# A change to a kernel

A Trainium2 kernel in raw Bass. Each change is traced through the code before it is run; then its result is given, and at the end why.

## The inputs

From the reference program:

~~~python
kernel_name = 'mk_vit_tower_d1_tok_img1024_r4_2e0b2f'
~~~

The reference program's inputs, by name, type and shape:

~~~text
x: float32 [16, 3, 96, 96]
L0_tok_W: float32 [256, 768]
L0_tok_b: float32 [256]
L0_tok_cls_token: float32 [1, 1, 256]
L0_tok_pos_embedding: float32 [1, 37, 256]
L0_attn_wq: float32 [256, 256]
L0_attn_wk: float32 [64, 256]
L0_attn_wv: float32 [64, 256]
L0_attn_wo: float32 [256, 256]
L0_ffn_w_router: float32 [256, 8]
L0_ffn_wi: float32 [8, 256, 1024]
L0_ffn_wo: float32 [8, 1024, 256]
~~~

## The kernel

This version passes the check below. Parts that the changes do not touch are left out, as marked.

~~~python
from contextlib import ExitStack
import numpy as np
import concourse.bass as bass
from concourse import mybir
F32 = mybir.dt.float32
BF16 = mybir.dt.bfloat16
I32 = mybir.dt.int32
U32 = mybir.dt.uint32
ALU = mybir.AluOpType
ACT = mybir.ActivationFunctionType
AX = mybir.AxisListType
P = 128
B, C, IMG, PATCH, D = 16, 3, 96, 16, 256
GRID = IMG // PATCH
S = GRID * GRID + 1
N = B * S
NC = -(-N // P)
LAST = N - (NC - 1) * P
KP = C * PATCH * PATCH // P
KD = D // P
NKV, GS, HD = 4, 4, 16
GT = NKV * S
MS = 2 * S
GV = NKV * (HD + 1)
IG = 2
NG = B // IG
BH = B // 2
HALF = N // 2
E, F, TOPK = 8, 1024, 2
FC = F // P
CAP = 192
CR = CAP // 2
BLOCKS = -(-N // CAP)
EROWS = BLOCKS * CAP
EPS = 1e-5
NEG = -1e30
def most_tiles_over():
    best = np.zeros(N * TOPK + 1, int)
    for _ in range(E):
        nxt = best.copy()
        for extra in range(1, BLOCKS):
            need = CAP * extra + 1
            nxt[need:] = np.maximum(nxt[need:], best[:-need] + extra)
        best = nxt
    return int(best[-1])
OVER = most_tiles_over()
OVER += OVER % 2
T_END = E + OVER
ROWS = E * EROWS + (OVER + 1) * CAP
DW = D + 16
EXTRA = {
    (2, "a"): [("W", 0)], (2, "b"): [("N", 0)], (3, "a"): [("X", 0)], (3, "b"): [("R", 0)],
    (4, "a"): [("K", 0), ("W", 1)], (4, "b"): [("N", 1)], (5, "a"): [("X", 1)], (5, "b"): [("R", 1)],
    (6, "a"): [("W", 2), ("K", 1)], (6, "b"): [("N", 2), ("X", 2)], (7, "a"): [("W", 3), ("R", 2), ("N", 3)],
    (7, "b"): [("W", 4), ("X", 3), ("K", 2), ("R", 3), ("N", 4), ("X", 4), ("K", 3), ("R", 4), ("K", 4)],
}
CHUNK_BANK = [7, 7, 0, 1, 7]
C_IDENT = 0
C_AMASK = C_IDENT + P
C_GMASK = C_AMASK + GT
C_VMASK = C_GMASK + NKV
C_UPPER = C_VMASK + 2 * NKV
C_EXPERT = C_UPPER + P
C_BASE = C_EXPERT + E
C_LIMIT = C_BASE + E
C_TILE = C_LIMIT + BLOCKS - 1
C_END = C_TILE + OVER
def constants():
    c = np.zeros((P, C_END), np.float32)
    p = np.arange(P)
    c[:, C_IDENT:C_IDENT + P] = np.eye(P)
    c[:, C_AMASK:C_AMASK + GT] = np.where(np.arange(GT)[None] % S > p[:, None] % S, NEG, 0.0)
    c[:, C_GMASK:C_GMASK + NKV] = (p[:, None] % (NKV * HD)) // HD == np.arange(NKV)[None]
    for pair in range(2):
        at = C_VMASK + pair * NKV
        c[:, at:at + NKV] = p[:, None] // S + 2 * pair == np.arange(NKV)[None]
    c[:, C_UPPER:C_UPPER + P] = p[:, None] < p[None]
    c[:, C_EXPERT:C_EXPERT + E] = np.arange(E)[None]
    c[:, C_BASE:C_BASE + E] = np.arange(E)[None] * EROWS
    c[:, C_LIMIT:C_LIMIT + BLOCKS - 1] = np.arange(1, BLOCKS)[None] * CAP
    c[:, C_TILE:C_TILE + OVER] = np.arange(OVER)[None]
    return c
def position_rows():
    n = np.arange(N)
    rows = np.zeros((S + 2, N), np.float32)
    for s in range(S):
        rows[s] = n % S == s
    rows[S] = n % S != 0
    rows[S + 1] = n % S == 0
    return rows
def rows_of(c):
    return P if c < NC - 1 else LAST
def images_of(c):
    return -(-(c * P + rows_of(c)) // (IG * S))
def vit_block(nc, patches, w_tok, bias, cls, pos, wq, wk, wv, wo, w_router, wi, w2, consts, pos_rows, out):
    ctx = ExitStack()
    with ctx:
        def sb(name, shape, dt=F32):
            return ctx.enter_context(nc.sbuf_tensor(name, shape, dt))
        def sem(name):
            return ctx.enter_context(nc.semaphore(name))
        rows = nc.dram_tensor("rows", [ROWS, DW], F32, kind="Internal").ap()
        res = nc.dram_tensor("res", [TOPK * N + CAP, D], F32, kind="Internal").ap()
# ... lines 104 to 107 left out
        cst = sb("cst", [P, C_END])
        wq_sb = sb("wq_sb", [P, KD, 2, P])
        wk_sb = sb("wk_sb", [P, KD, 2, NKV * HD])
        wv_sb = sb("wv_sb", [P, KD, NKV * HD])
        wo_sb = sb("wo_sb", [P, 2, D])
        wr_sb = sb("wr_sb", [P, KD, E])
        amask = sb("amask", [P, GT], BF16)
        ident_bf = sb("ident_bf", [P, P], BF16)
        upper_bf = sb("upper_bf", [P, P], BF16)
        ones_bf = sb("ones_bf", [P, P], BF16)
        half = sb("half", [P, 1])
        spare = sb("spare", [CR, 2, DW])
        h = sb("h", [P, NC, D])
        xn = sb("xn", [P, NC, D])
        xr = sb("xr", [P, NC, TOPK, DW])
        xnT = sb("xnT", [P, KD, N])
        stats = sb("stats", [P, NC, 6])
        mv = sb("mv", [P, NC, 2])
        var = sb("var", [P, NC, 2])
        root = sb("root", [P, NC])
        newton = sb("newton", [P, NC])
        rstd = sb("rstd", [P, NC])
        twice = sb("twice", [P, KD, B, 2, S])
        qT = sb("qT", [P, B, 2, S])
        kbd = sb("kbd", [P, B, NKV, S])
        vbd = sb("vbd", [MS, B, 2, NKV, HD + 1])
        top = sb("top", [MS, 2, 2, IG * NKV])
        prob = sb("prob", [MS, 2, 2, IG * NKV, S])
        probT = sb("probT", [MS, IG, 4 * MS])
        rsum = sb("rsum", [MS, 4 * NKV])
        ctxn = sb("ctxn", [MS, IG, 2 * NKV * HD])
        ctxT = sb("ctxT", [P, 2, N])
        best = sb("best", [P, NC, 8])
        best_at = sb("best_at", [P, NC, 8], U32)
        neg_top = sb("neg_top", [P, NC])
        ex = sb("ex", [P, NC, 8])
        den = sb("den", [P, NC])
        gate = sb("gate", [P, NC, TOPK])
        mask = sb("mask", [P, NC, TOPK, E])
        both = sb("both", [P, NC, E], BF16)
        base_bf = sb("base_bf", [1, E], BF16)
        place_k = sb("place_k", [P, NC, TOPK, E])
        slot_f = sb("slot_f", [P, NC, TOPK])
        slot = sb("slot", [P, NC, TOPK], I32)
        beyond = sb("beyond", [1, E, BLOCKS - 1])
        used = sb("used", [1, E])
        end = sb("end", [1, E])
        ended = sb("ended", [1, OVER, E])
        begun = sb("begun", [1, OVER, E])
        o_expert = sb("o_expert", [1, OVER])
        o_block = sb("o_block", [1, OVER])
        o_row = sb("o_row", [1, OVER])
        over_tab = sb("over_tab", [1, 2, OVER], I32)
        over_any = sb("over_any", [1, 1], I32)
        wi_sb = sb("wi_sb", [P, 2, KD, F])
        w2_sb = sb("w2_sb", [P, 2, FC, D])
        x_sb = sb("x_sb", [CR, 2, DW])
        to = sb("to", [CR, 2], I32)
        x_T = sb("x_T", [P, KD, CAP])
        hidT = sb("hidT", [P, FC, CAP])
        yT = sb("yT", [P, KD, CAP])
        y_sb = sb("y_sb", [CR, 2, D])
        picked = sb("picked", [P, NC, TOPK, D])
        ident = cst[:, C_IDENT:C_IDENT + P]
        ps = ctx.enter_context(nc.psum_tensor("ps", [P, 8, 512], F32))
        UP, DOWN, XT, YO = 0, 4, 6, 7
        pos_in = sem("pos_in")
        patch_in = [sem(f"patch_in{i}") for i in range(KP // 2)]
        const_in = sem("const_in")
        attn_in = sem("attn_in")
        wi_in = [sem(f"wi_in{i}") for i in range(2)]
        w2_in = [sem(f"w2_in{i}") for i in range(2)]
        cleared = sem("cleared")
        rows_ready = sem("rows_ready")
        const_ready = sem("const_ready")
        tok_done = sem("tok_done")
        h_ready = sem("h_ready")
        stats_ready = sem("stats_ready")
        root_ready = sem("root_ready")
        xn_ready = sem("xn_ready")
        xnT_done = sem("xnT_done")
        xnT_ready = sem("xnT_ready")
        twice_ready = sem("twice_ready")
        q_done = sem("q_done")
        q_ready = sem("q_ready")
        k_done = sem("k_done")
        k_ready = sem("k_ready")
        v_done = sem("v_done")
        v_ready = sem("v_ready")
        s_done = sem("s_done")
        top_ready = sem("top_ready")
        shifted = sem("shifted")
        p_ready = sem("p_ready")
        pT_done = sem("pT_done")
        pT_ready = sem("pT_ready")
        c_done = sem("c_done")
        rsum_ready = sem("rsum_ready")
        ctxn_ready = sem("ctxn_ready")
        cT_done = sem("cT_done")
        ctxT_ready = sem("ctxT_ready")
        wo_done = sem("wo_done")
        stats2_ready = sem("stats2_ready")
        root2_ready = sem("root2_ready")
        xn2_ready = sem("xn2_ready")
        xn2T_done = sem("xn2T_done")
        xn2T_ready = sem("xn2T_ready")
        logits_done = sem("logits_done")
        neg_ready = sem("neg_ready")
        ex_ready = sem("ex_ready")
        both_ready = sem("both_ready")
        rank_done = sem("rank_done")
        place_ready = sem("place_ready")
        slots_ready = sem("slots_ready")
        over_ready = sem("over_ready")
        scattered = sem("scattered")
        x_in = sem("x_in")
        to_ready = sem("to_ready")
        xT_done = sem("xT_done")
        xT_ready = sem("xT_ready")
        up_done = sem("up_done")
        hid_ready = sem("hid_ready")
        down_done = sem("down_done")
        yT_ready = sem("yT_ready")
        yo_done = sem("yo_done")
        y_ready = sem("y_ready")
        y_out = sem("y_out")
        picked_in = [sem(f"picked_in{c}") for c in range(NC)]
        out_ready = sem("out_ready")
        out_sent = sem("out_sent")
        step = sem("step")
        pool_step = sem("pool_step")
        block = ctx.enter_context(nc.Block())
        def over(eng):
            eng.wait_ge(over_ready, 1)
            return eng.value_load(over_any[0:1, 0:1], min_val=0, max_val=OVER) > 0
        @block.sync
        def _(sp):
            sp.dma_start(pos_rows_sb[:, :], pos_rows).then_inc(pos_in, 16)
            sp.dma_start(pos_sb[0:S, :], pos[0, :, :]).then_inc(pos_in, 16)
            sp.dma_start(pos_sb[S:S + 1, :], bias.rearrange("(a d) -> a d", a=1)).then_inc(pos_in, 16)
            sp.dma_start(pos_sb[S + 1:S + 2, :], cls[0, :, :]).then_inc(pos_in, 16)
            for i in range(KP // 2):
                k = slice(2 * i, 2 * i + 2)
                sp.dma_start(w_tok_sb[:, k, :], w_tok[:, k, :]).then_inc(patch_in[i], 16)
                sp.dma_start(patches_sb[:, k, :], patches[:, k, :]).then_inc(patch_in[i], 16)
            sp.dma_start(cst[:, :], consts).then_inc(const_in, 16)
            for i in range(2):
                sp.dma_start(wk_sb[:, :, i, :], wk).then_inc(attn_in, 16)
            sp.dma_start(wq_sb[:, :, :, :], wq).then_inc(attn_in, 16)
            sp.dma_start(wv_sb[:, :, :], wv).then_inc(attn_in, 16)
            sp.dma_start(wo_sb[:, :, :], wo).then_inc(attn_in, 16)
            sp.dma_start(wr_sb[:, :, :], w_router.rearrange("(k p) e -> p k e", p=P)).then_inc(attn_in, 16)
            sp.wait_ge(cleared, 1)
            sp.dma_start(rows.rearrange("(n p r) d -> p n (r d)", p=CR, r=2),
                         spare[:, :, :].rearrange("p r d -> p (r d)").unsqueeze(1)
                         .to_broadcast([CR, ROWS // CAP, 2 * DW])).then_inc(rows_ready, 16)
            def load_wi(e, i):
                sp.dma_start(wi_sb[:, i, :, :],
                             wi[bass.ds(e, 1), :, :].rearrange("a (k p) f -> p (a k) f", p=P)
                             ).then_inc(wi_in[i], 16)
            def load_w2(e, i):
                sp.dma_start(w2_sb[:, i, :, :].rearrange("p k d -> p (k d)"),
                             w2[bass.ds(e, 1), :, :].rearrange("a (p k) d -> p (a k d)", p=P)
                             ).then_inc(w2_in[i], 16)
            def load_x(row):
                sp.dma_start(x_sb[:, :, :], rows[bass.ds(row, CAP), :].rearrange("(p r) d -> p r d", r=2)
                             ).then_inc(x_in, 16)
            def tile(t, i, next_row, e_after):
                sp.wait_ge(xT_done, t + 1)
                sp.wait_ge(to_ready, t + 1)
                load_x(next_row)
                if e_after is not None:
                    sp.wait_ge(up_done, FC // 2 * (t + 1))
                    load_wi(e_after, i)
                    sp.wait_ge(down_done, t + 1)
                    load_w2(e_after, i)
            for i in range(2):
                load_wi(i, i)
                load_w2(i, i)
            sp.wait_ge(scattered, 16 * TOPK * NC)
            load_x(0)
            with sp.Fori(0, E // 2 - 1) as k:
                for i in range(2):
                    t = 2 * k + i
                    tile(t, i, (t + 1) * EROWS, t + 2)
            tile(E - 2, 0, (E - 1) * EROWS, None)
            with sp.If(over(sp)):
                def expert(t):
                    return sp.value_load(over_tab[0:1, 0, bass.ds(t - E, 1)], min_val=0, max_val=E - 1)
                def row(t):
                    return sp.value_load(over_tab[0:1, 1, bass.ds(t - E, 1)],
                                         min_val=0, max_val=ROWS - CAP)
                sp.wait_ge(xT_done, E)
                sp.wait_ge(to_ready, E)
                load_x(row(E))
                for i in range(2):
                    e = expert(E + i)
                    sp.wait_ge(up_done, FC // 2 * (E - 1 + i))
                    load_wi(e, i)
                    sp.wait_ge(down_done, E - 1 + i)
                    load_w2(e, i)
                with sp.Fori(E // 2, T_END // 2 - 1) as k:
                    for i in range(2):
                        t = 2 * k + i
                        tile(t, i, row(t + 1), expert(t + 2))
                tile(T_END - 2, 0, row(T_END - 1), None)
                sp.wait_ge(y_out, 32 * T_END)
            sp.wait_ge(y_out, 32 * E)
            for c in range(NC):
                n = rows_of(c)
                sp.dma_start(picked[0:n, c, :, :], res[0:TOPK * N, :].rearrange("(j n) d -> n j d", j=TOPK)
                             [c * P:c * P + n, :, :]).then_inc(picked_in[c], 16)
            for c in range(NC):
                n = rows_of(c)
                sp.wait_ge(out_ready, c + 1)
                sp.dma_start(out[c * P:c * P + n, :], h[0:n, c, :]).then_inc(out_sent, 16)
            sp.wait_ge(out_sent, 16 * NC)
        @block.gpsimd
        def _(pool):
            steps = [0]
            def chain(ins):
                steps[0] += 1
                ins.then_inc(pool_step, 1)
                pool.wait_ge(pool_step, steps[0])
            chain(pool.memset(spare[:, :, :], 0.0))
            pool.iota(spare[:, :, D:D + 1].bitcast(I32), [[1, 2], [0, 1]], base=TOPK * N,
                      channel_multiplier=2).then_inc(cleared, 1)
            chain(pool.memset(xr[:, :, :, D:DW], 0.0))
            pool.iota(xr[:, :, :, D:D + 1].bitcast(I32), [[P, NC], [N, TOPK], [0, 1]], base=0,
                      channel_multiplier=1).then_inc(rows_ready, 1)
            chain(pool.memset(half[:, :], -0.5))
            def root_of(c, wanted, ready):
                n = rows_of(c)
                pool.wait_ge(wanted, c + 1)
                pool.tensor_tensor(root[0:n, c:c + 1], var[0:n, c, 0:1], half[0:n, :], ALU.pow).then_inc(ready, 1)
            def scatter(c):
                n = rows_of(c)
                pool.wait_ge(slots_ready, c + 1)
                for j in range(TOPK):
                    pool.indirect_dma_start(
                        out=rows, out_offset=bass.IndirectOffsetOnAxis(ap=slot[0:n, c, j:j + 1], axis=0),
                        in_=xr[0:n, c, j, :], in_offset=None).then_inc(scattered, 16)
            for c in range(NC):
                root_of(c, stats_ready, root_ready)
# ... lines 352 to 361 left out
            def results(t):
                pool.wait_ge(y_ready, t + 1)
                if not (isinstance(t, int) and t == 0):
                    pool.wait_ge(y_out, 32 * t)
                pool.nop(nofuse=True)
                for r in range(2):
                    pool.indirect_dma_start(
                        out=res, out_offset=bass.IndirectOffsetOnAxis(ap=to[:, r:r + 1], axis=0),
                        in_=y_sb[:, r, :], in_offset=None).then_inc(y_out, 16)
            results(0)
            with pool.Fori(1, E) as t:
                results(t)
            with pool.If(over(pool)):
                with pool.Fori(E, T_END) as t:
                    results(t)
        @block.scalar
        def _(act):
            def first_rows(c):
                n = rows_of(c)
                act.wait_ge(tok_done, c + 1)
                act.activation(h[0:n, c, :], ps[0:n, c, 0:D], ACT.Copy).then_inc(h_ready, 1)
            def first_T(c):
                n = rows_of(c)
                act.wait_ge(xnT_done, c + 1)
                act.activation(xnT[:, :, c * P:c * P + n],
                               ps[:, 5 + c % 2, 0:KD * n].rearrange("p (k n) -> p k n", k=KD),
                               ACT.Copy).then_inc(xnT_ready, 1)
            def queries(j):
                for m in range(2):
                    act.wait_ge(q_done, 2 * j + m + 1)
                    act.activation(qT[:, BH * j:BH * j + BH, m, :],
                                   ps[:, (1, 4)[j] + m, 0:HALF].rearrange("p (b s) -> p b s", s=S),
                                   ACT.Copy).then_inc(q_ready, 1)
# ... lines 395 to 406 left out
            def exps(i):
                act.wait_ge(shifted, i + 1)
                act.activation(prob[:, i % 2, :, :, :], prob[:, i % 2, :, :, :], ACT.Exp,
                               scale=HD ** -0.5).then_inc(p_ready, 1)
            def probs_out(i):
                for b in range(IG):
                    act.wait_ge(pT_done, 2 * i + b + 1)
                    act.activation(probT[:, b, :], ps[0:MS, 4 + b, 0:4 * MS], ACT.Copy).then_inc(pT_ready, 1)
            def context_out(i):
                act.wait_ge(cT_done, i + 1)
                act.activation(
                    ctxT[:, :, i * IG * S:(i + 1) * IG * S].rearrange("p m (b s) -> p b m s", s=S),
                    ps[:, 6, IG * 2 * GV:IG * 2 * GV + IG * MS].rearrange("p (b m s) -> p b m s", b=IG, m=2),
                    ACT.Copy).then_inc(ctxT_ready, 1)
            def extra(i, at):
                for stage, c in EXTRA.get((i, at), ()):
                    n = rows_of(c)
                    bank = CHUNK_BANK[c]
                    if stage == "X":
                        act.wait_ge(xn2T_done, c + 1)
                        act.activation(xnT[:, :, c * P:c * P + n],
                                       ps[:, bank, D:D + KD * n].rearrange("p (k n) -> p k n", k=KD),
                                       ACT.Copy).then_inc(xn2T_ready, 1)
                    if stage == "R":
                        act.wait_ge(neg_ready, c + 1)
                        act.activation(ex[0:n, c, :], best[0:n, c, :], ACT.Exp, bias=neg_top[0:n, c:c + 1],
                                       accum_out=den[0:n, c:c + 1]).then_inc(ex_ready, 1)
# ... lines 434 to 444 left out
            def hidden(t):
                for q in range(FC // 2):
                    act.wait_ge(up_done, FC // 2 * t + q + 1)
                    act.activation(hidT[:, 2 * q:2 * q + 2, :],
                                   ps[:, UP + q, 0:2 * CAP].rearrange("p (k n) -> p k n", k=2),
                                   ACT.Gelu_apprx_tanh).then_inc(hid_ready, 1)
            with act.Fori(0, E) as t:
                hidden(t)
            with act.If(over(act)):
                with act.Fori(E, T_END) as t:
                    hidden(t)
        @block.vector
        def _(dve):
            steps = [0]
            def chain(ins):
                steps[0] += 1
                ins.then_inc(step, 1)
                dve.wait_ge(step, steps[0])
            dve.memset(ones_bf[:, :], 1.0).then_inc(const_ready, 1)
            def moments(c, ready):
                n = rows_of(c)
                chain(dve.bn_stats(stats[0:n, c, :], h[0:n, c, :]))
                chain(dve.bn_aggr(mv[0:n, c, :], stats[0:n, c, :]))
                dve.tensor_scalar(var[0:n, c, 0:1], mv[0:n, c, 1:2], EPS, None, ALU.add).then_inc(ready, 1)
                dve.tensor_scalar(var[0:n, c, 1:2], mv[0:n, c, 1:2], EPS, -0.5, ALU.add, ALU.mult).then_inc(step, 1)
                steps[0] += 1
            def normalise(c, wanted, dst, src, ready):
                n = rows_of(c)
                r, w = root[0:n, c:c + 1], newton[0:n, c:c + 1]
                dve.wait_ge(wanted, c + 1)
                dve.wait_ge(step, steps[0])
                chain(dve.tensor_scalar(w, r, var[0:n, c, 1:2], r, ALU.mult, ALU.mult))
                chain(dve.tensor_scalar(rstd[0:n, c:c + 1], w, 1.5, r, ALU.add, ALU.mult))
                dve.tensor_scalar(dst, src, mv[0:n, c, 0:1], rstd[0:n, c:c + 1],
                                  ALU.subtract, ALU.mult).then_inc(ready, 1)
            def doubled(j):
                for i in range(2):
                    dve.tensor_copy(
                        twice[:, :, BH * j:BH * j + BH, i, :],
                        xnT[:, :, j * HALF:(j + 1) * HALF].rearrange("p k (b s) -> p k b s", s=S)
                    ).then_inc(twice_ready, 1)
            def keys(j):
                dve.wait_ge(k_done, j + 1)
                for g in range(NKV):
                    dve.tensor_scalar(kbd[:, BH * j:BH * j + BH, g, :],
                                      ps[:, 3 * j, 0:HALF].rearrange("p (b t) -> p b t", t=S),
                                      cst[:, C_GMASK + g:C_GMASK + g + 1], None, ALU.mult).then_inc(k_ready, 1)
            vmask = cst[0:MS, C_VMASK:C_VMASK + 2 * NKV].rearrange("p (q g) -> p q g", q=2)
            def values(j):
                dve.wait_ge(v_done, j + 1)
                for pair in range(2):
                    dve.tensor_tensor(
                        vbd[:, BH * j:BH * j + BH, pair, :, 0:HD],
                        ps[0:MS, 7 - j, :].rearrange("p (b g d) -> p b g d", g=NKV, d=HD),
                        vmask[:, pair, :].unsqueeze(1).unsqueeze(3).to_broadcast([MS, BH, NKV, HD]),
                        ALU.mult).then_inc(v_ready, 1)
            def first_norm(c):
                n = rows_of(c)
                normalise(c, root_ready, xn[0:n, c, :], h[0:n, c, :], xn_ready)
# ... lines 504 to 525 left out
            def shift(i):
                par = i % 2
                sc = ps[0:MS, 2 * par:2 * par + 2, 0:IG * GT].rearrange("p m (g t) -> p m g t", t=S)
                dve.wait_ge(s_done, 2 * (i + 1))
                dve.tensor_reduce(top[:, par, :, :], sc, AX.X, ALU.max).then_inc(top_ready, 1)
                dve.wait_ge(top_ready, i + 1)
                if i >= 2:
                    dve.wait_ge(pT_done, 2 * (i - 1))
                dve.tensor_tensor(prob[:, par, :, :, :], sc,
                                  top[:, par, :, :].unsqueeze(3).to_broadcast([MS, 2, IG * NKV, S]),
                                  ALU.subtract).then_inc(shifted, 1)
            def context(i):
                dve.wait_ge(c_done, i + 1)
                acc = ps[0:MS, 6, 0:IG * 2 * GV].rearrange("p (r d) -> p r d", d=HD + 1)
                dve.reciprocal(rsum[:, :], acc[:, :, HD]).then_inc(rsum_ready, 1)
                dve.wait_ge(rsum_ready, i + 1)
                dve.tensor_tensor(ctxn[:, :, :].rearrange("p b (r d) -> p (b r) d", d=HD), acc[:, :, 0:HD],
                                  rsum[:, :].unsqueeze(2).to_broadcast([MS, 4 * NKV, HD]),
                                  ALU.mult).then_inc(ctxn_ready, 1)
            def extra(i, at):
                for stage, c in EXTRA.get((i, at), ()):
                    n = rows_of(c)
                    bank = CHUNK_BANK[c]
                    if stage == "W":
                        dve.wait_ge(wo_done, c + 1)
                        chain(dve.tensor_tensor(h[0:n, c, :], h[0:n, c, :], ps[0:n, bank, 0:D], ALU.add))
                        moments(c, stats2_ready)
                    if stage == "N":
                        normalise(c, root2_ready, xr[0:n, c, :, 0:D],
                                  h[0:n, c, :].unsqueeze(1).to_broadcast([n, TOPK, D]), xn2_ready)
                    if stage == "R":
                        dve.wait_ge(logits_done, c + 1)
                        logits = ps[0:n, bank, 0:E]
                        chain(dve.max(best[0:n, c, :], logits))
                        dve.tensor_scalar(neg_top[0:n, c:c + 1], best[0:n, c, 0:1], -1.0, None,
                                          ALU.mult).then_inc(neg_ready, 1)
                        chain(dve.max_index(best_at[0:n, c, :], best[0:n, c, :], logits))
                        chain(dve.tensor_tensor(
                            mask[0:n, c, :, :],
                            cst[0:n, C_EXPERT:C_EXPERT + E].unsqueeze(1).to_broadcast([n, TOPK, E]),
                            best_at[0:n, c, 0:TOPK].unsqueeze(2).to_broadcast([n, TOPK, E]), ALU.is_equal))
                        dve.tensor_tensor(both[0:n, c, :], mask[0:n, c, 0, :], mask[0:n, c, 1, :],
                                          ALU.add).then_inc(both_ready, 1)
                    if stage == "K":
                        dve.wait_ge(rank_done, c + 1)
                        dve.tensor_tensor(
                            place_k[0:n, c, :, :], mask[0:n, c, :, :],
                            ps[0:n, bank, 16:16 + E].unsqueeze(1).to_broadcast([n, TOPK, E]),
                            ALU.mult).then_inc(place_ready, 1)
                        dve.wait_ge(place_ready, c + 1)
                        chain(dve.tensor_reduce(slot_f[0:n, c, :], place_k[0:n, c, :, :], AX.X, ALU.add))
                        dve.tensor_copy(slot[0:n, c, :], slot_f[0:n, c, :]).then_inc(slots_ready, 1)
            shift(0)
            shift(1)
            for i in range(NG):
                context(i)
                extra(i, "a")
                if i + 2 < NG:
                    shift(i + 2)
                extra(i, "b")
            count = ps[0:1, CHUNK_BANK[NC - 1], 32:32 + E]
            chain(dve.tensor_tensor(
                beyond[:, :, :], count.unsqueeze(2).to_broadcast([1, E, BLOCKS - 1]),
                cst[0:1, C_LIMIT:C_LIMIT + BLOCKS - 1].unsqueeze(1).to_broadcast([1, E, BLOCKS - 1]), ALU.is_gt))
            chain(dve.tensor_reduce(used[:, :], beyond[:, :, :], AX.X, ALU.add))
            chain(dve.tensor_tensor_scan(end[:, :], used[:, :], used[:, :], 0.0, ALU.add, ALU.max))
            j_of = cst[0:1, C_TILE:C_TILE + OVER]
            ends = end[:, :].unsqueeze(1).to_broadcast([1, OVER, E])
            chain(dve.tensor_tensor(ended[:, :, :], ends, j_of.unsqueeze(2).to_broadcast([1, OVER, E]), ALU.is_le))
            chain(dve.tensor_reduce(o_expert[:, :], ended[:, :, :], AX.X, ALU.add))
            chain(dve.tensor_tensor(begun[:, :, :], ended[:, :, :], ends, ALU.mult))
            chain(dve.tensor_reduce(o_block[:, :], begun[:, :, :], AX.X, ALU.max))
            chain(dve.tensor_tensor(o_block[:, :], j_of, o_block[:, :], ALU.subtract))
            chain(dve.tensor_scalar(o_block[:, :], o_block[:, :], 1.0, float(CAP), ALU.add, ALU.mult))
            chain(dve.scalar_tensor_tensor(o_row[:, :], o_expert[:, :], float(EROWS), o_block[:, :],
                                           ALU.mult, ALU.add))
            dve.tensor_scalar(over_tab[:, 0, :], o_expert[:, :], float(E - 1), None, ALU.min)
            chain(dve.tensor_copy(over_tab[:, 1, :], o_row[:, :]))
            dve.tensor_copy(over_any[:, :], end[:, E - 1:E]).then_inc(over_ready, 1)
            dve.wait_ge(ex_ready, NC)
            for c in range(NC):
                n = rows_of(c)
                chain(dve.reciprocal(den[0:n, c:c + 1], den[0:n, c:c + 1]))
                chain(dve.tensor_scalar(gate[0:n, c, :], ex[0:n, c, 0:TOPK], den[0:n, c:c + 1], None, ALU.mult))
            def rows_T(t):
                dve.wait_ge(xT_done, t + 1)
                dve.tensor_copy(x_T[:, :, :],
                                ps[:, XT, 0:KD * CAP].rearrange("p (k n) -> p k n", k=KD)).then_inc(xT_ready, 1)
            def targets(t):
                if not (isinstance(t, int) and t == 0):
                    dve.wait_ge(y_out, 32 * t)
                dve.tensor_copy(to[:, :], x_sb[:, :, D].bitcast(I32)).then_inc(to_ready, 1)
            def result(t):
                dve.wait_ge(down_done, t + 1)
                dve.tensor_copy(yT[:, :, :], ps[:, DOWN:DOWN + KD, 0:CAP]).then_inc(yT_ready, 1)
                dve.wait_ge(yo_done, t + 1)
                if not (isinstance(t, int) and t == 0):
                    dve.wait_ge(y_out, 32 * t)
                dve.tensor_copy(y_sb[:, :, :],
                                ps[0:CR, YO, :].rearrange("p (r d) -> p r d", r=2)).then_inc(y_ready, 1)
            rows_T(0)
            targets(0)
            rows_T(1)
            result(0)
            with dve.Fori(1, E - 1) as t:
                targets(t)
                rows_T(t + 1)
                result(t)
            targets(E - 1)
            result(E - 1)
            with dve.If(over(dve)):
                rows_T(E)
                with dve.Fori(E, T_END - 1) as t:
                    targets(t)
                    rows_T(t + 1)
                    result(t)
                targets(T_END - 1)
                result(T_END - 1)
            for c in range(NC):
                n = rows_of(c)
                dve.wait_ge(picked_in[c], 16)
                chain(dve.scalar_tensor_tensor(h[0:n, c, :], picked[0:n, c, 0, :], gate[0:n, c, 0:1],
                                               h[0:n, c, :], ALU.mult, ALU.add))
                dve.scalar_tensor_tensor(h[0:n, c, :], picked[0:n, c, 1, :], gate[0:n, c, 1:2],
                                         h[0:n, c, :], ALU.mult, ALU.add).then_inc(out_ready, 1)
        @block.tensor
        def _(pe):
            def embed(c, k):
                n = rows_of(c)
                mm = pe.matmul(ps[0:n, c, 0:D], patches_sb[:, k, c * P:c * P + n], w_tok_sb[:, k, :],
                               start=False, stop=(k == KP - 1))
                if k == KP - 1:
                    mm.then_inc(tok_done, 1)
            def first_T(c):
                n = rows_of(c)
                pe.wait_ge(xn_ready, c + 1)
                if c >= 2:
                    pe.wait_ge(xnT_ready, c - 1)
                for k in range(KD):
                    mm = pe.transpose(ps[:, 5 + c % 2, k * n:(k + 1) * n], xn[0:n, c, k * P:(k + 1) * P],
                                      ident[0:n, 0:n])
                mm.then_inc(xnT_done, 1)
            pe.wait_ge(pos_in, 64)
            for c in range(NC):
                n = rows_of(c)
                pe.matmul(ps[0:n, c, 0:D], pos_rows_sb[:, c * P:c * P + n], pos_sb[:, :], start=True, stop=False)
            for k in range(KP):
                if k % 2 == 0:
                    pe.wait_ge(patch_in[k // 2], 32)
                for c in range(2):
                    embed(c, k)
            for k in range(KP):
                embed(2, k)
# ... lines 679 to 684 left out
            def project(j):
                for k in range(KD):
                    mm = pe.matmul(ps[:, 3 * j, 0:HALF], wk_sb[:, k, :, :].rearrange("p i f -> p (i f)"),
                                   xnT[:, k, j * HALF:(j + 1) * HALF], start=(k == 0), stop=(k == KD - 1))
                mm.then_inc(k_done, 1)
                for m in range(2):
                    for k in range(KD):
                        mm = pe.matmul(ps[:, (1, 4)[j] + m, 0:HALF], wq_sb[:, k, m, :],
                                       xnT[:, k, j * HALF:(j + 1) * HALF], start=(k == 0), stop=(k == KD - 1))
                    mm.then_inc(q_done, 1)
            def values(j):
                pe.wait_ge(twice_ready, 2 * (j + 1))
                for b in range(BH):
                    for k in range(KD):
                        mm = pe.matmul(ps[0:MS, 7 - j, b * NKV * HD:(b + 1) * NKV * HD],
                                       twice[:, k, BH * j + b, :, :].rearrange("p i s -> p (i s)"),
                                       wv_sb[:, k, :], start=(k == 0), stop=(k == KD - 1))
                mm.then_inc(v_done, 1)
            pe.wait_ge(attn_in, 96)
# ... lines 704 to 713 left out
            def scores(i, m):
                for b in range(IG):
                    dst = ps[0:MS, 2 * (i % 2) + m, b * GT:(b + 1) * GT]
                    pe.matmul(dst, ident_bf[0:MS, 0:MS], amask[0:MS, :], start=True, stop=False)
                    mm = pe.matmul(
                        dst, qT[m * 64:m * 64 + 64, IG * i + b, :, :].rearrange("p m s -> p (m s)"),
                        kbd[m * 64:m * 64 + 64, IG * i + b, :, :].rearrange("p g t -> p (g t)"),
                        start=False, stop=True)
                mm.then_inc(s_done, 1)
            def probs_T(i):
                pe.wait_ge(p_ready, i + 1)
                if i >= 1:
                    pe.wait_ge(pT_ready, 2 * i)
                for b in range(IG):
                    for m in range(2):
                        for g in range(2):
                            n = (2 * m + g) * MS
                            src = prob[:, i % 2, m, b * NKV + 2 * g:b * NKV + 2 * g + 2, :]
                            mm = pe.transpose(ps[0:MS, 4 + b, n:n + MS], src.rearrange("p g t -> p (g t)"),
                                              ident[0:MS, 0:MS])
                    mm.then_inc(pT_done, 1)
# ... lines 735 to 747 left out
            def context_T(i):
                pe.wait_ge(ctxn_ready, i + 1)
                for b in range(IG):
                    at = IG * 2 * GV + b * MS
                    mm = pe.transpose(ps[:, 6, at:at + MS], ctxn[:, b, :], ident[0:MS, 0:MS])
                mm.then_inc(cT_done, 1)
            def extra(i, at):
                for stage, c in EXTRA.get((i, at), ()):
                    n = rows_of(c)
                    bank = CHUNK_BANK[c]
                    if stage == "W":
                        pe.wait_ge(ctxT_ready, images_of(c))
                        if c in (1, 4):
                            pe.wait_ge(place_ready, {1: 1, 4: 2}[c])
                        for m in range(2):
                            mm = pe.matmul(ps[0:n, bank, 0:D], ctxT[:, m, c * P:c * P + n], wo_sb[:, m, :],
                                           start=(m == 0), stop=(m == 1))
                        mm.then_inc(wo_done, 1)
                    if stage == "X":
                        pe.wait_ge(xn2_ready, c + 1)
                        for k in range(KD):
                            mm = pe.transpose(ps[:, bank, D + k * n:D + (k + 1) * n],
                                              xr[0:n, c, 0, k * P:(k + 1) * P], ident[0:n, 0:n])
                        mm.then_inc(xn2T_done, 1)
                    if stage == "R":
                        pe.wait_ge(xn2T_ready, c + 1)
                        for k in range(KD):
                            mm = pe.matmul(ps[0:n, bank, 0:E], xnT[:, k, c * P:c * P + n], wr_sb[:, k, :],
                                           start=(k == 0), stop=(k == KD - 1))
                        mm.then_inc(logits_done, 1)
                    if stage == "K":
                        pe.wait_ge(both_ready, c + 1)
                        pe.matmul(ps[0:n, bank, 16:16 + E], ones_bf[0:1, 0:n], base_bf[:, :], start=True, stop=False)
                        for d in range(c):
                            pe.matmul(ps[0:n, bank, 16:16 + E], ones_bf[0:P, 0:n], both[:, d, :],
                                      start=False, stop=False)
                        mm = pe.matmul(ps[0:n, bank, 16:16 + E], upper_bf[0:n, 0:n], both[0:n, c, :],
                                       start=False, stop=True)
                        if c == NC - 1:
                            for d in range(NC):
                                r = rows_of(d)
                                mm = pe.matmul(ps[0:n, bank, 32:32 + E], ones_bf[0:r, 0:n], both[0:r, d, :],
                                               start=(d == 0), stop=(d == NC - 1))
                        mm.then_inc(rank_done, 1)
            pe.wait_ge(const_ready, 5)
            pe.wait_ge(q_ready, 4)
            pe.wait_ge(k_ready, 2 * NKV)
            pe.wait_ge(v_ready, 5)
            for i in range(2):
                for m in range(2):
                    scores(i, m)
            probs_T(0)
            for i in range(NG):
                more = i + 2 < NG
                if more:
                    pe.wait_ge(shifted, i + 1)
                    scores(i + 2, 0)
                context(i)
                if i == NG - 2:
                    pe.wait_ge(shifted, NG)
                extra(i, "a")
                if more:
                    scores(i + 2, 1)
                if i + 1 < NG:
                    probs_T(i + 1)
                context_T(i)
                extra(i, "b")
            def rows_T(t):
                pe.wait_ge(x_in, 16 * (t + 1))
                if not (isinstance(t, int) and t == 0):
                    pe.wait_ge(xT_ready, t)
                for k in range(KD):
                    for r in range(2):
                        at = k * CAP + r * CR
                        mm = pe.transpose(ps[:, XT, at:at + CR], x_sb[:, r, k * P:(k + 1) * P],
                                          ident[0:CR, 0:CR])
                mm.then_inc(xT_done, 1)
            def up(t, i, parts):
                for q in parts:
                    if not (isinstance(t, int) and t == 0):
                        pe.wait_ge(hid_ready, FC // 2 * (t - 1) + q + 1)
                    for f in (2 * q, 2 * q + 1):
                        for k in range(KD):
                            mm = pe.matmul(ps[:, UP + q, (f % 2) * CAP:(f % 2 + 1) * CAP],
                                           wi_sb[:, i, k, f::FC], x_T[:, k, :],
                                           start=(k == 0), stop=(k == KD - 1))
                    mm.then_inc(up_done, 1)
            def down(t, i, parts):
                for f in parts:
                    if f % 2 == 0:
                        pe.wait_ge(hid_ready, FC // 2 * t + f // 2 + 1)
                    for k in range(KD):
                        mm = pe.matmul(ps[:, DOWN + k, 0:CAP], w2_sb[:, i, f, k * P:(k + 1) * P],
                                       hidT[:, f, :], start=(f == 0), stop=(f == FC - 1))
                if f == FC - 1:
                    mm.then_inc(down_done, 1)
            def result_T(t):
                pe.wait_ge(yT_ready, t + 1)
                if not (isinstance(t, int) and t == 0):
                    pe.wait_ge(y_ready, t)
                for r in range(2):
                    for k in range(KD):
                        at = r * D + k * P
                        mm = pe.transpose(ps[0:CR, YO, at:at + P], yT[:, k, r * CR:(r + 1) * CR], ident)
                mm.then_inc(yo_done, 1)
            def start(t, i, k):
                rows_T(t)
                pe.wait_ge(wi_in[i], 16 * (k + 1))
                pe.wait_ge(xT_ready, t + 1)
                up(t, i, range(FC // 2))
            def tile(t, i, k, k_next):
                pe.wait_ge(w2_in[i], 16 * (k + 1))
                down(t, i, range(FC // 2))
                rows_T(t + 1)
                down(t, i, range(FC // 2, FC))
                pe.wait_ge(wi_in[1 - i], 16 * (k_next + 1))
                pe.wait_ge(xT_ready, t + 2)
                up(t + 1, 1 - i, range(1))
                result_T(t)
                up(t + 1, 1 - i, range(1, FC // 2))
            def finish(t, i, k):
                pe.wait_ge(w2_in[i], 16 * (k + 1))
                down(t, i, range(FC))
                result_T(t)
            def tiles(first, last, loop_from):
                for t in range(first, 2 * loop_from):
                    tile(t, t % 2, t // 2, (t + 1) // 2)
                with pe.Fori(loop_from, last // 2) as k:
                    tile(2 * k, 0, k, k)
                    tile(2 * k + 1, 1, k, k + 1)
                tile(last - 1, 0, (last - 1) // 2, last // 2)
                finish(last, 1, last // 2)
            start(0, 0, 0)
            tiles(0, E - 1, 1)
            with pe.If(over(pe)):
                start(E, 0, E // 2)
                tiles(E, T_END - 1, E // 2)
def kernel(x, L0_tok_W, L0_tok_b, L0_tok_cls_token, L0_tok_pos_embedding, L0_attn_wq, L0_attn_wk, L0_attn_wv,
           L0_attn_wo, L0_ffn_w_router, L0_ffn_wi, L0_ffn_wo):
    import concourse.bacc as bacc
    from concourse.bass_utils import run_bass_kernel_spmd
    x, w, wq, wk, wv, wo = (np.asarray(a) for a in (x, L0_tok_W, L0_attn_wq, L0_attn_wk, L0_attn_wv, L0_attn_wo))
    patches = np.zeros((C * PATCH * PATCH, N), x.dtype)
    patches.reshape(-1, B, S)[:, :, 1:] = \
        x.reshape(B, C, GRID, PATCH, GRID, PATCH).transpose(1, 3, 5, 0, 2, 4).reshape(-1, B, S - 1)
    def by_partition(a):
        return np.ascontiguousarray(a.reshape(a.shape[0] // P, P, -1).transpose(1, 0, 2))
    q = wq.T.reshape(D, NKV, 2, 2, HD).transpose(0, 3, 2, 1, 4).reshape(KD, P, 2, P).transpose(1, 0, 2, 3)
    o = wo.T.reshape(NKV, 2, 2, HD, D).transpose(2, 1, 0, 3, 4).reshape(2, P, D).transpose(1, 0, 2)
    arrays = {
# ... lines 898 to 905 left out
    args = [nc.dram_tensor(f"in_{n}", a.shape, mybir.dt.from_np(a.dtype), kind="ExternalInput").ap()
            for n, a in arrays.items()]
    out = nc.dram_tensor("out", (N, D), F32, kind="ExternalOutput").ap()
    vit_block(nc, *args, out)
    r = run_bass_kernel_spmd(nc, [{f"in_{n}": a for n, a in arrays.items()}], core_ids=[0])
    return r.results[0]["out"].reshape(B, S, D)
~~~

## The check

Each version is built for the chip and then run in the instruction-level simulator with its race detector on. The run must end, and the outputs must be finite and agree with the reference within bounds. A version can fail by a data race, a semaphore race, a deadlock, NaN or inf, wrong values, a read of memory that it has not written, or a refusal by the build. The simulator fills memory that was never written with NaN and refuses most reads of bytes that still belong to an earlier tile.

## Change 1, to the kernel above

~~~diff
--- before.py
+++ after.py
@@ -28,7 +28,7 @@
 HALF = N // 2
 E, F, TOPK = 8, 1024, 2
 FC = F // P
-CAP = 192
+CAP = 130
 CR = CAP // 2
 BLOCKS = -(-N // CAP)
 EROWS = BLOCKS * CAP
~~~

### Trace

1. Single hunk: `CAP` 192 → 130. It alters `CR`, `BLOCKS`, `EROWS`, `OVER`, `T_END`, `ROWS`, the constant columns, DRAM `rows` and `res`, the tiles `spare`, `x_sb`, `to`, `x_T`, `hidT`, `yT`, `y_sb`, the tiles sized by `BLOCKS` or `OVER`, column ranges in banks `UP`, `DOWN`, `XT`, and the partitions used in `YO`.

2. Numbers. S = 37, N = 592, NC = 5, LAST = 80. CR = 65. BLOCKS = ceil(592/130) = 5, against 4. EROWS = 650, against 768. For OVER, nine extra blocks cost at least 9·130 + 3 = 1173 of 1184 assignments, and ten cost over 1300; so 9, rounded to 10. T_END = 18, ROWS = 5200 + 11·130 = 6630 = 51·130.

3. Do the fill and row views divide? `"(n p r) d -> p n (r d)"` gives 51·65·2 = 6630, exact. The iota in `spare` gives 1184 + 2p + r, at most 1313, and `res` has 1184 + 130 = 1314 rows. `load_x` takes 130 rows as 65 × 2. In bounds.

4. PSUM. `XT` transposes write `at = k * CAP + r * CR`, at most 195 + 65 = 260 columns. `UP` uses 260 columns, `DOWN` 130, `YO` 512. All fit a 512-value bank. Start partitions remain 0. Transposes over 65 partitions are fp32, and the 2-byte pairing rule does not apply to them. Legal.

5. Loop counts. `sp.Fori(0, 3)` and the tail do not depend on CAP. In the overflow part `Fori(4, 8)` covers t = 8 to 15, then `tile(16)` loads row 17. PE `tiles(8, 17, 4)` loops k = 4 to 7, then tile 16 and finish 17. DVE targets t = 8 to 17; `results` runs 8 to 17, so `y_out` reaches 32·18. DMA splits of 65 partitions use fewer engines, yet each completion still totals 16. No deadlock appears here.

6. Overflow rows. An idle entry with expert 8 and end 0 has j = 9: 8·650 + 10·130 = 6500 = ROWS − CAP. The `max_val` holds. This arithmetic is fp32 and exact.

7. Is slot arithmetic exact too? Stage K adds `pe.matmul(ps[0:n, bank, 16:16 + E], ones_bf[0:1, 0:n], base_bf[:, :], start=True, stop=False)`, then counts from `both`. The counts are 0/1 sums in fp32 PSUM. The base passes through `base_bf = sb("base_bf", [1, E], BF16)`, while the constant is `np.arange(E)[None] * EROWS`. The line that fills `base_bf` is among those left out, but any value it holds is bf16, with 8 significant bits.

8. Old bases: e·768 = 3e·256, the odd factor at most 21, so exact. New bases: 650 = 325·2, and 325 needs 9 bits. Spacing at 650 is 4; nearest values are 648 and 652, a tie, and neither is 650. With ties to even: 650→648, 1300→1296, 1950→1952, 2600→2592, 3250→3248, 3900→3904, 4550→4544. None of the seven nonzero bases survives.

9. Consequence for expert 1. Its first tokens are scattered to rows 648, 649, 650 and so on. The sync queue loads tile 1 with `(t + 1) * EROWS` = 650. Rows 648 and 649 belong to expert 0's fifth block (520 to 649), read only when expert 0 has more than 520 tokens; near-even routing gives about 148. Experts 2 (4 rows), 4 (8), 5 (2) and 7 (6) lose their first tokens likewise. A round-up at 650 would not rescue 2600 or 3250, which no bf16 value equals. Low bases leave early rows unread; experts 3 and 6 start late, which the tiles tolerate except at a block's end.

10. What follows for a lost token? `results` writes `res` only at targets carried by loaded rows. The lost token's id never reaches `to`, so its row of `res` is never written in the printed lines. `picked` then loads every row of `res[0:TOPK * N]`, including it. Unwritten memory holds NaN, and `dve.scalar_tensor_tensor(h[0:n, c, :], picked[...], gate[...], ...)` carries NaN into `h` and `out`.

11. Is the category settled? The read itself is of unwritten DRAM by a DMA, within bounds; what it delivers is NaN, found on the way or in the output. Had the omitted lines filled `res`, the result would be finite but wrong. No tile storage is reused here.

12. Weighing: shapes, banks and waits hold. The bf16 expert base is certain on every schedule and drops tokens. The forecast is NaN from unwritten result rows, with wrong values or a reported unwritten read as lesser alternatives.

Verdict before the run: it produces NaN or inf (chance of passing: 3 in 100).

### Result

The version produced NaN or inf.

~~~text
NonfiniteError: res has 5632 nan elements, 8.59375%
~~~

## Trying a fix

Steps 8 to 10 found this fault. The message's 5632 NaN elements in `res` are 22 rows of D = 256, the sum of step 9's losses, 2 + 4 + 8 + 2 + 6. Its 8.59375% makes 65536 elements, one full `picked` load of 128 × 2 × 256.

~~~diff
--- before.py
+++ after.py
@@ -32,5 +32,5 @@
 CR = CAP // 2
 BLOCKS = -(-N // CAP)
-EROWS = BLOCKS * CAP
+EROWS = -(-BLOCKS * CAP // 32) * 32
 EPS = 1e-5
 NEG = -1e30
@@ -47,5 +47,5 @@
 OVER += OVER % 2
 T_END = E + OVER
-ROWS = E * EROWS + (OVER + 1) * CAP
+ROWS = (-(-E * EROWS // CAP) + OVER + 1) * CAP
 DW = D + 16
 EXTRA = {
~~~

`EROWS` becomes 672 = 21·32, so every base is 21e·32 with 21e at most 147, exact in bf16. Five blocks need 650 rows and fit. `ROWS` becomes 6890 = 53·130, so the fill still divides, and the idle row 5376 + 1300 = 6676 stays below `ROWS - CAP` = 6760. `CAP` stays 130. The main risk is the overflow part: near-even counts of about 148 now take it, and a fault there may have been hidden. Its printed counts and waits match. Chance of passing: 88 in 100.

The patched version passed the check.

The pass confirms the cure: with `EROWS` at 672 every base is exact in bf16, and `CAP` stays 130. The patched version was not run on a chip. The `ROWS` hunk keeps the fill view divisible by `CAP`, but neither hunk was tested alone. The price is 22 more rows per expert, and 260 more in `rows`. Stage K could instead add the fp32 `C_BASE` columns of `cst` after the rank matmuls.

## Why change 1 failed

The deciding rule is bf16 precision, applied to the code: a base that passes through `base_bf` must fit 8 significant bits, while the loads use the exact integer `(t + 1) * EROWS`. The fill of `base_bf` is left out. Before the change `EROWS` was 768, and e · 768 = 3e · 256 is exact in bf16. A chip would drop the same tokens and combine whatever `res` held (not run).

The trace in hindsight. The forecast was right. Step 8 decided it by rounding the seven bases, and step 9 gave the rows lost for experts 1, 2, 4, 5 and 7.

One clause of step 9 does not hold: a tie rule that sends 650 up to 652 also sends 2600 up to 2608, so expert 4 would start late and would not lose its first tokens. Expert 5 would still lose 2, since 3250 becomes 3248 either way.

Steps 7 and 8 rested on the left-out fill of `base_bf`; the match of the lost rows supports ties going to even, and the pass of the patched version supports the rounding as the fault. Step 11 left open whether omitted lines fill `res`. The message settles that for these rows, and shows the NaN caught in `res`, before `out`. Experts 3 and 6, which start 2 and 4 rows late, add no lost row to the reported chunk.

To carry over. When a size constant that sets row bases is changed, follow every product of it into narrow dtypes: a base held in bf16 must fit 8 significant bits, or it disagrees with the same base computed exactly elsewhere.
